# A change to a kernel

A Trainium2 kernel in raw Bass. Each change is traced through the code before it is run; then its result is given, and at the end why.

## The inputs

From the reference program:

~~~python
kernel_name = 'mk_adj_resnorm_d1_adj_r2_20b569'
_drawn_inputs = setup_inputs
def setup_inputs(seed: int=0):
    np.random.seed(seed)
    _w = jnp.asarray
    def _rec_inputs():
        import jax
        import jax.numpy as jnp
        _gk = jax.random.key(seed)
        x = 0.0002141 + 1 * jax.random.normal(jax.random.fold_in(_gk, 1), (8192, 128), jnp.float32)
        _a = jax.random.bernoulli(jax.random.fold_in(_gk, 2), 0.000976562, (8192, 8192))
        _a = jnp.logical_or(_a, jnp.swapaxes(_a, -1, -2))
        _a = jnp.logical_or(_a, jnp.eye(8192, dtype=bool))
        adj = _a.astype(jnp.int32)
        return (x, adj)
    x, adj = _rec_inputs()
    def _L0_gnn_setup():
        import jax, jax.numpy as jnp
        import numpy as np
        N, IN_DIM, OUT_DIM, K = (3072, 128, 32, 4)
        NEG_SLOPE = 0.2
        key = jax.random.key(seed)
        k1, k2, k3, k4 = jax.random.split(key, 4)
        h = jax.random.normal(k1, (N, IN_DIM), dtype=jnp.float32)
        adj = jax.random.randint(k2, (N, N), 0, 2, dtype=jnp.int32)
        W = jax.random.normal(k3, (OUT_DIM * K, IN_DIM), dtype=jnp.float32) * (1.414 / np.sqrt(IN_DIM))
        a = jax.random.normal(k4, (K, 2 * OUT_DIM), dtype=jnp.float32) * (1.414 / np.sqrt(OUT_DIM))
        return {'h': h, 'adj': adj, 'W': W, 'a': a}
    _L0_gnn_all = _L0_gnn_setup()
    _L0_gnn_in = {k: v for k, v in _L0_gnn_all.items() if k in ('W', 'a')}
    del _L0_gnn_all
    return {'x': x, 'adj': adj, 'L0_gnn_W': _L0_gnn_in['W'], 'L0_gnn_a': _L0_gnn_in['a']}
def setup_inputs(seed=0):
    import zlib
    import numpy as np
    out = dict(_drawn_inputs(seed))
    spreads = {}
    factors = {}
    for name, (base, spread) in spreads.items():
        noise = np.random.default_rng([zlib.crc32(name.encode()), seed]).standard_normal(out[name].shape)
        drawn = base * np.exp(spread * noise) if base else spread * noise
        out[name] = jnp.asarray(drawn.astype(out[name].dtype))
    for name, factor in factors.items():
        out[name] = (out[name] * factor).astype(out[name].dtype)
    return out
~~~

## The kernel

This version passes the check below.

~~~python
from contextlib import ExitStack
import concourse.bass as bass
from concourse import mybir
def gat_layernorm(nc, x, adj, W, a, out):
    fp32, bf16, fp16, i32 = mybir.dt.float32, mybir.dt.bfloat16, mybir.dt.float16, mybir.dt.int32
    u8, i8, fp8 = mybir.dt.uint8, mybir.dt.int8, mybir.dt.float8e4
    ALU = mybir.AluOpType
    ACT = mybir.ActivationFunctionType
    AX = mybir.AxisListType
    P = 128
    N, D_IN = x.shape
    HEADS, D_OUT = a.shape[0], a.shape[1] // 2
    D_ALL = HEADS * D_OUT
    SLOPE, EPS = 0.2, 1e-5
    STEEP = 2.0 ** 40
    EXPONENT_BITS = 0x7F800000
    TINY = 1e-37
    ONES = 0x01010101
    U, E = 2, 2
    IB = U * E
    ROWS = IB * P
    GROUPS = N // ROWS
    QUADS = N // ROWS
    JB = N // P
    TJ = 4
    NW = 4
    XT = N // ROWS
    NA = 4
    N8 = 2
    NS = 4
    NL = 2
    WORDS = ROWS * IB // 4
    HC = D_OUT + 1
    BP, FP = 3, 2
    BC, FC = BP * HC, FP * HC
    CH = BC + FC
    CHUNKS = IB * HEADS
    PER_BANK = 512 // CH
    BANKS = -(-CHUNKS // PER_BANK)
    USED = PER_BANK * CH
    PC = D_ALL + 2 * HEADS
    DVE_TILES = [(n, 3) for n in range(IB)] + [(3, 2), (3, 1)]
    POOL_TILES = []
    ACT_TILES = [(n, h) for n in range(IB) for h in range(HEADS) if (n, h) not in DVE_TILES + POOL_TILES]
    ctx = ExitStack()
    with ctx:
        def sb(name, shape, dt):
            return ctx.enter_context(nc.sbuf_tensor(name, shape, dt))
        def sem(name):
            return ctx.enter_context(nc.semaphore(name))
        G_words = sb("G", [P, JB, HEADS * BC], bf16)
        G = G_words[:, :, :].rearrange("p j (h s c) -> p j h s c", h=HEADS, s=BP)
        F = sb("F", [P, JB, HEADS, FP, HC], fp16)
        s_all = sb("s_all", [P, 2, HEADS, ROWS], fp32)
        adj_t = sb("adj_t", [P, NA, IB, ROWS], i32)
        edge = sb("edge", [P, N8, IB, ROWS], i8)
        step = sb("step", [P, NS, HEADS, WORDS], i32)
        rest = sb("rest", [P, NL, HEADS, WORDS], i32)
        xr = sb("xr", [P, 2, IB, D_IN], fp32)
        res, y = xr[:, 0], xr[:, 1]
        edge16 = edge[:, :, :, :].bitcast(bf16)
        step_u8, step_f8, rest_f8 = (
            t[:, :, :, :].bitcast(dt).rearrange("p n h (u i e) -> p n h u i e", u=U, e=E)
            for t, dt in ((step, u8), (step, fp8), (rest, fp8)))
        S_words = step[:, :, :, :].rearrange("p n h w -> p (n h w)").bitcast(fp32)
        w_sb, identf, proj = S_words[:, 0:D_IN], S_words[:, D_IN:D_IN + P], S_words[:, D_IN + P:D_IN + P + PC]
        a_blk = sb("a_blk", [P, 2 * HEADS], fp32)
        identb = sb("identb", [P, P], bf16)
        zeros = sb("zeros", [P, 2], bf16)
        s_row = S_words[0:HEADS, D_IN + P + PC:D_IN + P + PC + 2 * ROWS].rearrange("p (n r) -> p n r", n=2)
        sd = sb("sd", [P, JB, 2 * HEADS], fp32)
        d_steep, d_neg = sd[:, :, 0:HEADS], sd[:, :, HEADS:2 * HEADS]
        Bv, Fv = (s_all[:, 1, h, 0:JB * HEADS].rearrange("p (j h) -> p j h", h=HEADS) for h in range(2))
        alpha = sb("alpha", [P, JB, HEADS], fp32)
        beta = sb("beta", [P, JB, HEADS], fp32)
        d_part = sb("d_part", [P, HEADS], fp32)
        d_max = sb("d_max", [P, HEADS], fp32)
        wh_part = sb("wh_part", [P, 2 * XT], fp32)
        wh_big = sb("wh_big", [P, 2], fp32)
        sigma = sb("sigma", [P, 2], fp32)
        late = sb("late", [P, CHUNKS * CH], fp32)
        WIDE = TJ * HEADS * 2 * HC
        in_S = D_IN + P + PC + 2 * ROWS
        wide = [part.rearrange("p (t h k c) -> p t h k c", t=TJ, h=HEADS, k=2)
                for start, words in ((0, late), (in_S, S_words))
                for part in (words[:, start + n * WIDE:start + (n + 1) * WIDE] for n in range(NW // 2))]
        xT = late[:, 0:2 * ROWS].rearrange("p (n r) -> p n r", n=2)
        acc_sb = late[:, :].rearrange("p (k c) -> p k c", c=CH)
        rden = sb("rden", [P, IB, HEADS], fp32)
        stats = sb("stats", [P, IB, 6], fp32)
        mv = sb("mv", [P, IB, 2], fp32)
        rstd = sb("rstd", [P, IB], fp32)
        eps_t = sb("eps_t", [P, 1], fp32)
        half_t = sb("half_t", [P, IB], fp32)
        Wh = G_words[:, :, :].bitcast(fp32)[:, :, 0:D_ALL]
        bank = [ctx.enter_context(nc.psum_tensor(f"bank{n}", [P, 512], fp32)) for n in range(8)]
        acc, tr, sp = bank[0:BANKS], bank[BANKS:8], bank[BANKS - 2:BANKS]
        edgeT16 = [t[:, :].bitcast(bf16).rearrange("p (u i) -> p u i", u=U) for t in tr]
        edgeT = [t[:, :].bitcast(i32).unsqueeze(1).to_broadcast([P, HEADS, WORDS]) for t in tr]
        sT = nc.dram_tensor("sT_scratch", [HEADS, N], fp32, kind="Internal").ap()
        x_v = x.rearrange("(t u p e) f -> t p u e f", u=U, p=P, e=E)
        o_v = out.rearrange("(t u p e) f -> t p u e f", u=U, p=P, e=E)
        adj_v = adj.rearrange("(g u p e) (q n) -> g q p u e n", u=U, p=P, e=E, n=ROWS)
        sT_v = sT.rearrange("h (t n) -> t h n", n=ROWS)
        def blocks(t):
            return t.rearrange("p (u e) f -> p u e f", u=U)
        consts_set = sem("consts_set")
        w_loaded = sem("w_loaded")
        x_loaded = [sem(f"x_loaded{n}") for n in range(2)]
        xT_psum = sem("xT_psum")
        xT_copied = sem("xT_copied")
        wT_psum = sem("wT_psum")
        proj_set = sem("proj_set")
        wh_psum = sem("wh_psum")
        wh_copied = sem("wh_copied")
        s_copied = sem("s_copied")
        s_stored = sem("s_stored")
        s_loaded = [sem(f"s_loaded{n}") for n in range(2)]
        d_part_set = sem("d_part_set")
        d_max_set = sem("d_max_set")
        args_set = sem("args_set")
        exps_set = sem("exps_set")
        wide_set = sem("wide_set")
        part_set = sem("part_set")
        f_set = sem("f_set")
        rest1_set = sem("rest1_set")
        rest2_set = sem("rest2_set")
        adj_loaded = [sem(f"adj_loaded{n}") for n in range(NA)]
        edge_set = sem("edge_set")
        transposed = sem("transposed")
        act_compared = sem("act_compared")
        dve_compared = sem("dve_compared")
        pool_compared = sem("pool_compared")
        step_set = sem("step_set")
        step_taken = sem("step_taken")
        rest_set = sem("rest_set")
        rest_done = sem("rest_done")
        acc_done = sem("acc_done")
        acc_dve = sem("acc_dve")
        acc_act = sem("acc_act")
        res_loaded = sem("res_loaded")
        var_set = sem("var_set")
        rstd_set = sem("rstd_set")
        y_set = sem("y_set")
        stored = sem("stored")
        dve_chain = sem("dve_chain")
        def chunks_of(b):
            return min(PER_BANK, CHUNKS - b * PER_BANK)
        def quad_no(g, q):
            return g * QUADS + q
        def at(eng, n):
            return n if isinstance(n, int) else eng.snap(n)
        block = ctx.enter_context(nc.Block())
        LEAD = 4
        def done(n):
            return n + LEAD
        @block.sync
        def _(sync):
            sync.sem_inc(stored, 16 * LEAD)
            sync.sem_inc(s_stored, 16 * LEAD)
            sync.dma_start(w_sb, W[:, :]).then_inc(w_loaded, 16)
            sync.wait_ge(consts_set, 1)
            for h in range(HEADS):
                for side in range(2):
                    sync.dma_start(a_blk[h * D_OUT:(h + 1) * D_OUT, side * HEADS + h:side * HEADS + h + 1],
                                   a[h:h + 1, side * D_OUT:(side + 1) * D_OUT].rearrange("o n -> n o")
                                   ).then_inc(w_loaded, 16)
            def x_tile(t, n, waits):
                if waits:
                    sync.wait_ge(xT_psum, t - 1)
                sync.dma_start(blocks(xr[:, n]), x_v[t]).then_inc(x_loaded[n], 16)
            def s_store(t, n):
                sync.wait_ge(s_copied, done(t + 1))
                sync.dma_start(sT_v[t], s_row[:, n]).then_inc(s_stored, 16)
            x_tile(0, 0, False)
            x_tile(1, 1, False)
            with sync.Fori(0, XT // 2 - 1) as u:
                t = 2 * u
                for n in range(2):
                    x_tile(t + n + 2, n, True)
                    s_store(t + n, n)
            for n in range(2):
                s_store(XT - 2 + n, n)
            sync.wait_ge(s_stored, 16 * done(XT))
            def load_s(g, n):
                src = sT_v[g].unsqueeze(0).to_broadcast([P, HEADS, ROWS])
                sync.dma_start(s_all[:, n], src).then_inc(s_loaded[n], 16)
            def load_adj(g, q):
                sync.wait_ge(edge_set, done(at(sync, quad_no(g, q) - NA + 1)))
                for u in range(U):
                    sync.dma_start(adj_t[:, q % NA, u * E:(u + 1) * E], adj_v[g, q, :, u]).then_inc(adj_loaded[q % NA], 16)
            CLOSED = 13
            def group(g, n, first=False, last=False):
                for q in range(QUADS):
                    load_adj(g, q)
                    if q == CLOSED:
                        if first:
                            sync.wait_ge(part_set, done(3 * (JB // TJ)))
                        else:
                            sync.wait_ge(y_set, done(g))
                            sync.dma_start(o_v[g - 1], blocks(y)).then_inc(stored, 16)
                        if not last:
                            load_s(g + 1, 1 - n)
                        sync.dma_start(blocks(res), x_v[g]).then_inc(res_loaded, 16)
            load_s(0, 0)
            group(0, 0, first=True)
            with sync.Fori(0, GROUPS // 2 - 1) as u:
                g = 2 * u + 1
                group(g, 1)
                group(g + 1, 0)
            group(GROUPS - 1, 1, last=True)
            sync.wait_ge(y_set, done(GROUPS))
            sync.dma_start(o_v[GROUPS - 1], blocks(y)).then_inc(stored, 16)
            sync.wait_ge(stored, 16 * done(GROUPS))
        @block.gpsimd
        def _(pool):
            pool.sem_inc(edge_set, LEAD)
            nc.gpsimd.memset(a_blk[:, :], 0.0)
            nc.gpsimd.memset(zeros[:, :], 0.0)
            nc.gpsimd.memset(eps_t[:, :], EPS)
            nc.gpsimd.memset(half_t[:, :], -0.5)
            nc.gpsimd.memset(identb[:, :], 0.0)
            nc.gpsimd.memset(identf, 0.0).then_inc(consts_set, 1)
            pool.wait_ge(consts_set, 1)
            nc.gpsimd.affine_select(out=identb[:, :], in_=identb[:, :], compare_op=ALU.not_equal, fill=1.0,
                                    base=0, pattern=[[-1, P]], channel_multiplier=1).then_inc(consts_set, 1)
            nc.gpsimd.affine_select(out=identf, in_=identf, compare_op=ALU.not_equal, fill=1.0,
                                    base=0, pattern=[[-1, P]], channel_multiplier=1).then_inc(consts_set, 1)
            pool.wait_ge(d_part_set, 1)
            nc.gpsimd.partition_all_reduce(d_max[:, :], d_part[:, :], P, bass.bass_isa.ReduceOp.max).then_inc(d_max_set, 1)
            pool.wait_ge(d_part_set, 2)
            nc.gpsimd.partition_all_reduce(wh_big[:, 1:2], wh_big[:, 0:1], P, bass.bass_isa.ReduceOp.max).then_inc(d_max_set, 1)
            with pool.Fori(0, JB // TJ // NW) as u:
                m = NW * u
                for n in range(NW):
                    pool.wait_ge(part_set, done(3 * m + NW + n + 1))
                    nc.gpsimd.tensor_tensor(wide[n][:, :, :, 0], wide[n][:, :, :, 0], G[:, bass.ds((m + n) * TJ, TJ), :, 1, :],
                                            ALU.subtract).then_inc(rest2_set, 1)
            def take_edges(k):
                pool.wait_ge(adj_loaded[k % NA], 16 * U * (k // NA + 1))
                if k >= N8:
                    pool.wait_ge(transposed, k - N8 + 1)
                nc.gpsimd.tensor_scalar(edge[:, k % N8], adj_t[:, k % NA], 1.0, -1.0, ALU.min, ALU.max).then_inc(edge_set, 1)
            def inverse_deviation(g):
                pool.wait_ge(var_set, g + 1)
                nc.gpsimd.tensor_tensor(rstd[:, :], mv[:, :, 1], half_t[:, :], ALU.pow).then_inc(rstd_set, 1)
            for k in range(N8):
                take_edges(k)
            for g in range(GROUPS):
                if POOL_TILES:
                    pool.wait_ge(s_loaded[g % 2], 16 * (g // 2 + 1))
                for q in range(QUADS):
                    k = quad_no(g, q)
                    if POOL_TILES:
                        if k >= NS:
                            pool.wait_ge(rest_done, k - NS + 1)
                        for n, h in POOL_TILES:
                            last = nc.gpsimd.tensor_scalar(step_u8[:, k % NS, h, n // E, :, n % E], s_all[:, g % 2, h],
                                                           d_neg[:, q * IB + n, h:h + 1], None, ALU.is_ge)
                        last.then_inc(pool_compared, 1)
                    if k + N8 < GROUPS * QUADS:
                        if DVE_TILES:
                            pool.wait_ge(dve_compared, k + 1)
                        take_edges(k + N8)
                    if q == 9 and g > 0:
                        inverse_deviation(g - 1)
            inverse_deviation(GROUPS - 1)
        @block.scalar
        def _(act):
            for ready in (part_set, xT_copied, s_copied, acc_act):
                act.sem_inc(ready, LEAD)
            act.wait_ge(wT_psum, 1)
            nc.scalar.copy(proj, sp[0][:, 0:PC]).then_inc(proj_set, 1)
            with act.Fori(0, XT // 2) as u:
                t = 2 * u
                for n in range(2):
                    act.wait_ge(xT_psum, t + n + 1)
                    if n == 0:
                        act.wait_ge(wh_psum, done(t))
                    nc.scalar.copy(xT[:, n], tr[n][:, :]).then_inc(xT_copied, 1)
                for n in range(2):
                    act.wait_ge(wh_psum, done(t + n + 1))
                    act.wait_ge(s_stored, 16 * done(t))
                    nc.scalar.copy(s_row[:, n], sp[n][0:HEADS, :]).then_inc(s_copied, 1)
            act.wait_ge(args_set, 1)
            nc.scalar.activation(Bv[:, :, :], Bv[:, :, :], ACT.Exp)
            nc.scalar.activation(Fv[:, :, :], Fv[:, :, :], ACT.Exp, scale=SLOPE)
            nc.scalar.activation(alpha[:, :, :], alpha[:, :, :], ACT.Exp)
            nc.scalar.activation(beta[:, :, :], beta[:, :, :], ACT.Exp).then_inc(exps_set, 1)
            with act.Fori(0, JB // TJ // NW) as u:
                m = NW * u
                for part, ready in ((0, wide_set), (1, rest1_set), (2, rest2_set)):
                    for n in range(NW):
                        act.wait_ge(ready, m + n + 1)
                        blk = bass.ds((m + n) * TJ, TJ)
                        last = nc.scalar.copy(G[:, blk, :, part, :], wide[n][:, :, :, 0])
                        if part == 0:
                            last = nc.scalar.activation(F[:, blk, :, 0, :], wide[n][:, :, :, 1], ACT.Copy,
                                                        scale=sigma[:, 0:1])
                        last.then_inc(part_set, 1)
            act.wait_ge(part_set, done(3 * (JB // TJ)))
            act.wait_ge(f_set, JB // TJ)
            def take_sums(g):
                act.wait_ge(acc_done, g + 1)
                act.wait_ge(y_set, done(g))
                for b in range(BANKS // 2, BANKS):
                    n_ch = chunks_of(b)
                    nc.scalar.copy(late[:, b * USED:b * USED + n_ch * CH], acc[b][:, 0:n_ch * CH]).then_inc(acc_act, 1)
            def group(g, n, first=False):
                act.wait_ge(s_loaded[n], 8 * (g + 2 - n))
                for q in range(QUADS):
                    if not first or q >= NS:
                        act.wait_ge(rest_done, at(act, quad_no(g, q) - NS + 1))
                    for b, h in ACT_TILES:
                        last = nc.scalar.activation(step_u8[:, q % NS, h, b // E, :, b % E], s_all[:, n, h], ACT.Sigmoid,
                                                    scale=STEEP, bias=d_steep[:, q * IB + b, h:h + 1])
                    last.then_inc(act_compared, 1)
                    if q == 1 and not first:
                        take_sums(g - 1)
            group(0, 0, first=True)
            with act.Fori(0, GROUPS // 2 - 1) as u:
                g = 2 * u + 1
                group(g, 1)
                group(g + 1, 0)
            group(GROUPS - 1, 1)
            take_sums(GROUPS - 1)
        @block.vector
        def _(dve):
            links = [0]
            def link(ins):
                links[0] += 1
                ins.then_inc(dve_chain, 1)
                return links[0]
            for ready in (wh_copied, acc_dve, y_set):
                dve.sem_inc(ready, LEAD)
            with dve.Fori(0, XT // 2) as u:
                t = 2 * u
                for n in range(2):
                    dve.wait_ge(wh_psum, done(t + n + 1))
                    for half in range(2):
                        src = acc[2 * n + half][:, 0:2 * PC].rearrange("p (b c) -> p b c", b=2)
                        blk = bass.ds((t + n) * IB + 2 * half, 2)
                        nc.vector.tensor_copy(Wh[:, blk, :], src[:, :, 0:D_ALL])
                        nc.vector.tensor_reduce(wh_part[:, bass.ds(2 * (t + n) + half, 1)], src[:, :, 0:D_ALL], AX.XY,
                                                ALU.max, apply_absolute_value=True)
                        nc.vector.tensor_copy(sd[:, blk, :], src[:, :, D_ALL:PC]).then_inc(wh_copied, 1)
            dve.wait_ge(wh_copied, done(2 * XT))
            s_c, d_c = sd[:, :, 0:HEADS], sd[:, :, HEADS:2 * HEADS]
            nc.vector.tensor_reduce(d_part[:, :], d_c.rearrange("p j h -> p h j"), AX.X, ALU.max).then_inc(d_part_set, 1)
            dve.wait_ge(dve_chain, link(nc.vector.tensor_reduce(wh_big[:, 0:1], wh_part[:, :], AX.X, ALU.max)))
            nc.vector.tensor_scalar(wh_big[:, 0:1], wh_big[:, 0:1], 1.0, None, ALU.max).then_inc(d_part_set, 1)
            dve.wait_ge(d_max_set, 1)
            D_b = d_max[:, :].unsqueeze(1).to_broadcast([P, JB, HEADS])
            nc.vector.tensor_tensor(Bv[:, :, :], d_c, D_b, ALU.subtract)
            nc.vector.tensor_tensor(Fv[:, :, :], d_c, D_b, ALU.subtract)
            dve.wait_ge(dve_chain, link(nc.vector.tensor_tensor(alpha[:, :, :], s_c, D_b, ALU.add)))
            dve.wait_ge(dve_chain, link(nc.vector.scalar_tensor_tensor(
                beta[:, :, :], alpha[:, :, :], SLOPE, alpha[:, :, :], ALU.mult, ALU.max)))
            zs = late[:, 0:JB * HEADS].rearrange("p (j h) -> p j h", h=HEADS)
            dve.wait_ge(dve_chain, link(nc.vector.tensor_tensor(zs, alpha[:, :, :], beta[:, :, :], ALU.subtract)))
            dve.wait_ge(dve_chain, link(nc.vector.scalar_tensor_tensor(
                beta[:, :, :], alpha[:, :, :], SLOPE, beta[:, :, :], ALU.mult, ALU.subtract)))
            dve.wait_ge(dve_chain, link(nc.vector.tensor_scalar(d_steep, d_neg, STEEP, None, ALU.mult)))
            nc.vector.tensor_scalar(d_neg, d_neg, -1.0, None, ALU.mult)
            nc.vector.tensor_copy(alpha[:, :, :], zs).then_inc(args_set, 1)
            dve.wait_ge(d_max_set, 2)
            dve.wait_ge(dve_chain, link(nc.vector.tensor_scalar(
                sigma[:, 0:1].bitcast(i32), wh_big[:, 1:2].bitcast(i32), EXPONENT_BITS, None, ALU.bitwise_and)))
            dve.wait_ge(dve_chain, link(nc.vector.tensor_scalar(sigma[:, 1:2], sigma[:, 0:1], 2.0 ** -14, None, ALU.mult)))
            dve.wait_ge(dve_chain, link(nc.vector.reciprocal(sigma[:, 0:1], sigma[:, 1:2])))
            dve.wait_ge(exps_set, 1)
            nc.vector.tensor_scalar(beta[:, :, :], beta[:, :, :], sigma[:, 1:2], None, ALU.mult)
            def weigh(m, n):
                blk = bass.ds((m + n) * TJ, TJ)
                wh = Wh[:, blk, :].rearrange("p j (h c) -> p j h c", h=HEADS)
                for k, v in enumerate((Bv, Fv)):
                    vb = v[:, blk, :]
                    nc.vector.tensor_copy(wide[n][:, :, :, k, D_OUT], vb)
                    last = nc.vector.tensor_tensor(wide[n][:, :, :, k, 0:D_OUT], wh,
                                                   vb.unsqueeze(3).to_broadcast([P, TJ, HEADS, D_OUT]), ALU.mult)
                last.then_inc(wide_set, 1)
            dve.wait_ge(args_set, 1)
            with dve.Fori(0, JB // TJ // NW) as u:
                m = NW * u
                for n in range(NW):
                    dve.wait_ge(part_set, done(3 * m - NW + n + 1))
                    weigh(m, n)
                for n in range(NW):
                    dve.wait_ge(part_set, done(3 * m + n + 1))
                    blk = bass.ds((m + n) * TJ, TJ)
                    for t in range(TJ):
                        last = nc.vector.scalar_tensor_tensor(
                            F[:, (m + n) * TJ + t, :, 1, :], wide[n][:, t, :, 1], sigma[:, 0:1],
                            F[:, (m + n) * TJ + t, :, 0, :], ALU.mult, ALU.subtract)
                    last.then_inc(f_set, 1)
                    nc.vector.tensor_tensor(wide[n][:, :, :, 0], wide[n][:, :, :, 0], G[:, blk, :, 0, :],
                                            ALU.subtract).then_inc(rest1_set, 1)
            dve.wait_ge(part_set, done(3 * (JB // TJ)))
            dve.wait_ge(f_set, JB // TJ)
            def compare(g, q, n, waits=True):
                if DVE_TILES:
                    if q == 0:
                        dve.wait_ge(s_loaded[n], 8 * (g + 2 - n))
                    if waits:
                        dve.wait_ge(rest_done, at(dve, quad_no(g, q) - NS + 1))
                    for b, h in DVE_TILES:
                        last = nc.vector.tensor_scalar(step_u8[:, q % NS, h, b // E, :, b % E], s_all[:, n, h],
                                                       d_neg[:, q * IB + b, h:h + 1], None, ALU.is_ge)
                    last.then_inc(dve_compared, 1)
            def take_step(g, q):
                nth = at(dve, quad_no(g, q) + 1)
                dve.wait_ge(transposed, nth)
                dve.wait_ge(act_compared, nth)
                if POOL_TILES:
                    dve.wait_ge(pool_compared, nth)
                if DVE_TILES:
                    dve.wait_ge(dve_compared, nth)
                nc.vector.tensor_tensor(step[:, q % NS], step[:, q % NS], edgeT[q % 2],
                                        ALU.bitwise_and).then_inc(step_set, 1)
            def take_rest(g, q, waits=True):
                nth = at(dve, quad_no(g, q) + 1)
                dve.wait_ge(step_set, nth)
                if waits:
                    dve.wait_ge(rest_done, at(dve, quad_no(g, q) - NL + 1))
                nc.vector.scalar_tensor_tensor(rest[:, q % NL], step[:, q % NS], ONES, edgeT[q % 2],
                                               ALU.bitwise_xor, ALU.bitwise_and).then_inc(rest_set, 1)
            CHAIN0, CHAIN_STEP = links[0], 10
            def finish(g):
                got = [0]
                def then(ins):
                    got[0] += 1
                    ins.then_inc(dve_chain, 1)
                def wait_last():
                    dve.wait_ge(dve_chain, CHAIN0 + g * CHAIN_STEP + got[0])
                rows = bass.ds(g * IB, IB)
                def per_row(v, width):
                    return v.rearrange("p b h -> p (b h)").unsqueeze(2).to_broadcast([P, CHUNKS, width])
                top, low = acc_sb[:, :, 0:HC], acc_sb[:, :, BC:BC + HC]
                dve.wait_ge(acc_act, done((g + 1) * (BANKS - BANKS // 2)))
                dve.wait_ge(acc_dve, done((g + 1) * (BANKS // 2)))
                nc.vector.tensor_tensor(low, low, acc_sb[:, :, BC + HC:CH], ALU.add)
                then(nc.vector.tensor_tensor(top, top, acc_sb[:, :, HC:2 * HC], ALU.add))
                yield
                wait_last()
                then(nc.vector.tensor_tensor(top, top, acc_sb[:, :, 2 * HC:BC], ALU.add))
                yield
                wait_last()
                nc.vector.tensor_tensor(low, low, per_row(beta[:, rows, :], HC), ALU.mult)
                then(nc.vector.tensor_tensor(top, top, per_row(alpha[:, rows, :], HC), ALU.mult))
                yield
                wait_last()
                then(nc.vector.tensor_tensor(top, top, low, ALU.add))
                yield
                wait_last()
                then(nc.vector.tensor_scalar(rden[:, :, :], top[:, :, D_OUT].rearrange("p (b h) -> p b h", h=HEADS),
                                             TINY, None, ALU.max))
                yield
                wait_last()
                then(nc.vector.reciprocal(rden[:, :, :], rden[:, :, :]))
                yield
                wait_last()
                dve.wait_ge(stored, 16 * done(g))
                then(nc.vector.tensor_tensor(y.rearrange("p b (h c) -> p (b h) c", h=HEADS), top[:, :, 0:D_OUT],
                                             per_row(rden[:, :, :], D_OUT), ALU.mult))
                yield
                wait_last()
                dve.wait_ge(res_loaded, 16 * g + 16)
                then(nc.vector.tensor_tensor(y, y, res, ALU.add))
                yield
                wait_last()
                for b in range(IB):
                    last = nc.vector.bn_stats(stats[:, b], y[:, b])
                then(last)
                wait_last()
                yield
                for b in range(IB):
                    last = nc.vector.bn_aggr(mv[:, b], stats[:, b])
                then(last)
                yield
                wait_last()
                assert got[0] == CHAIN_STEP
                nc.vector.tensor_scalar(mv[:, :, 1], mv[:, :, 1], EPS, None, ALU.add).then_inc(var_set, 1)
                for _ in range(4):
                    yield
                dve.wait_ge(rstd_set, g + 1)
                for b in range(IB):
                    last = nc.vector.tensor_scalar(y[:, b], y[:, b], mv[:, b, 0:1], rstd[:, b:b + 1],
                                                   ALU.subtract, ALU.mult)
                last.then_inc(y_set, 1)
            def take_sums(g):
                dve.wait_ge(acc_done, g + 1)
                for b in range(BANKS // 2):
                    nc.vector.tensor_copy(late[:, b * USED:(b + 1) * USED], acc[b][:, 0:USED]).then_inc(acc_dve, 1)
            def group(g, n, first=False, last=False):
                closing = iter(()) if first else finish(g - 1)
                for q in range(QUADS):
                    take_step(g, q)
                    if q + 1 < QUADS:
                        compare(g, q + 1, n, waits=not first or q + 1 >= NS)
                    elif not last:
                        compare(g + 1, 0, 1 - n)
                    if q == 0 and not first:
                        take_sums(g - 1)
                    elif q > 0:
                        next(closing, None)
                    take_rest(g, q, waits=not first or q >= NL)
                    if q > 0:
                        next(closing, None)
                for _ in closing:
                    pass
            compare(0, 0, 0, waits=False)
            group(0, 0, first=True)
            with dve.Fori(0, GROUPS // 2 - 1) as u:
                g = 2 * u + 1
                group(g, 1)
                group(g + 1, 0)
            group(GROUPS - 1, 1, last=True)
            take_sums(GROUPS - 1)
            for _ in finish(GROUPS - 1):
                pass
        @block.tensor
        def _(pe):
            pe.sem_inc(wh_psum, LEAD)
            pe.wait_ge(consts_set, 3)
            pe.wait_ge(w_loaded, 16 * (1 + 2 * HEADS))
            nc.tensor.transpose(sp[0][:, 0:P], w_sb, identf)
            nc.tensor.matmul(sp[0][:, P:PC], w_sb, a_blk[:, :], start=True, stop=True).then_inc(wT_psum, 1)
            pe.wait_ge(proj_set, 1)
            with pe.Fori(0, XT // 2) as u:
                t = 2 * u
                for n in range(2):
                    pe.wait_ge(x_loaded[n], 8 * t + 16)
                    pe.wait_ge(xT_copied, done(t))
                    for b in range(IB):
                        last = nc.tensor.transpose(tr[n][:, b * P:(b + 1) * P], xr[:, n, b], identf)
                    last.then_inc(xT_psum, 1)
                for n in range(2):
                    pe.wait_ge(xT_copied, done(t + n + 1))
                    if n == 0:
                        pe.wait_ge(wh_copied, done(2 * t))
                        pe.wait_ge(s_copied, done(t))
                    for b in range(IB):
                        nc.tensor.matmul(acc[2 * n + b // 2][:, (b % 2) * PC:(b % 2 + 1) * PC],
                                         xT[:, n, b * P:(b + 1) * P], proj, start=True, stop=True)
                    nc.tensor.matmul(sp[n][0:HEADS, :], proj[:, D_ALL:D_ALL + HEADS], xT[:, n],
                                     start=True, stop=True).then_inc(wh_psum, 1)
            def transpose_edges(q):
                for u in range(U):
                    for b in range(IB):
                        last = nc.tensor.transpose(edgeT16[q % 2][:, u, b * P:(b + 1) * P],
                                                   edge16[:, q % N8, b, u * P:(u + 1) * P], identb[:, :])
                last.then_inc(transposed, 1)
            def add_quad(q, matrix, values, width, first):
                for n in range(IB):
                    for h in range(HEADS):
                        for b in range(IB):
                            c = b * HEADS + h
                            col = c % PER_BANK * CH + first
                            last = nc.tensor.matmul(acc[c // PER_BANK][:, col:col + width],
                                                    matrix[:, h, n // E, b * P:(b + 1) * P, n % E],
                                                    values[:, q * IB + n, h].rearrange("p s c -> p (s c)"),
                                                    start=False, stop=False, skip_group_check=True)
                return last
            def open_sums(g):
                pe.wait_ge(acc_dve, done(g * (BANKS // 2)))
                pe.wait_ge(acc_act, done(g * (BANKS - BANKS // 2)))
                for b in range(BANKS):
                    nc.tensor.matmul(acc[b][:, USED:USED + 2], identb[:, :], zeros[:, :], start=True, stop=False,
                                     skip_group_check=True)
            def close_sums():
                for b in range(BANKS):
                    last = nc.tensor.matmul(acc[b][:, USED:USED + 2], identb[:, :], zeros[:, :], start=False, stop=True,
                                            skip_group_check=True)
                last.then_inc(acc_done, 1)
            def group(g, last=False):
                open_sums(g)
                for q in range(QUADS):
                    k = quad_no(g, q)
                    pe.wait_ge(step_set, at(pe, k + 1))
                    pe.sem_inc(step_taken, 1)
                    add_quad(q, step_f8[:, q % NS], G, BC, 0)
                    pe.wait_ge(rest_set, at(pe, k + 1))
                    if q + 2 < QUADS or not last:
                        pe.wait_ge(edge_set, done(at(pe, k + 3)))
                        transpose_edges(q + 2)
                    else:
                        pe.sem_inc(step_taken, 1)
                    add_quad(q, rest_f8[:, q % NL], F, FC, BC).then_inc(rest_done, 1)
                close_sums()
            pe.wait_ge(s_copied, done(XT))
            for k in range(2):
                pe.wait_ge(edge_set, done(k + 1))
                transpose_edges(k)
            pe.wait_ge(part_set, done(3 * (JB // TJ)))
            pe.wait_ge(f_set, JB // TJ)
            with pe.Fori(0, GROUPS - 1) as g:
                group(g)
            group(GROUPS - 1, last=True)
_INS = ["x", "adj", "L0_gnn_W", "L0_gnn_a"]
def kernel(**inputs):
    import numpy as np
    import concourse.bacc as bacc
    from concourse.bass_utils import run_bass_kernel_spmd
    nc = bacc.Bacc("TRN2", target_bir_lowering=False, num_devices=1)
    arrays, args = {}, []
    for name in _INS:
        v = np.ascontiguousarray(inputs[name])
        arrays[f"in_{name}"] = v
        args.append(nc.dram_tensor(f"in_{name}", v.shape, mybir.dt.from_np(v.dtype), kind="ExternalInput").ap())
    shape = inputs["x"].shape
    args.append(nc.dram_tensor("out", shape, mybir.dt.float32, kind="ExternalOutput").ap())
    gat_layernorm(nc, *args)
    r = run_bass_kernel_spmd(nc, [arrays], core_ids=[0])
    return r.results[0]["out"]
~~~

## The check

Each version is built for the chip and then run in the instruction-level simulator with its race detector on. The run must end, and the outputs must be finite and agree with the reference within bounds. A version can fail by a data race, a semaphore race, a deadlock, NaN or inf, wrong values, a read of memory that it has not written, or a refusal by the build. The simulator fills memory that was never written with NaN and refuses most reads of bytes that still belong to an earlier tile.

## Change 1, to the kernel above

~~~diff
--- before.py
+++ after.py
@@ -39,8 +39,8 @@
     BANKS = -(-CHUNKS // PER_BANK)
     USED = PER_BANK * CH
     PC = D_ALL + 2 * HEADS
-    DVE_TILES = [(n, 3) for n in range(IB)] + [(3, 2), (3, 1)]
-    POOL_TILES = []
+    DVE_TILES = [(n, 3) for n in range(IB)]
+    POOL_TILES = [(3, 2), (2, 2), (3, 1), (2, 1)]
     ACT_TILES = [(n, h) for n in range(IB) for h in range(HEADS) if (n, h) not in DVE_TILES + POOL_TILES]
     ctx = ExitStack()
     with ctx:
@@ -256,7 +256,7 @@
                             pool.wait_ge(rest_done, k - NS + 1)
                         for n, h in POOL_TILES:
                             last = nc.gpsimd.tensor_scalar(step_u8[:, k % NS, h, n // E, :, n % E], s_all[:, g % 2, h],
-                                                           d_neg[:, q * IB + n, h:h + 1], None, ALU.is_ge)
+                                                           STEEP, d_steep[:, q * IB + n, h:h + 1], ALU.mult, ALU.add)
                         last.then_inc(pool_compared, 1)
                     if k + N8 < GROUPS * QUADS:
                         if DVE_TILES:
@@ -415,8 +415,8 @@
                     dve.wait_ge(pool_compared, nth)
                 if DVE_TILES:
                     dve.wait_ge(dve_compared, nth)
-                nc.vector.tensor_tensor(step[:, q % NS], step[:, q % NS], edgeT[q % 2],
-                                        ALU.bitwise_and).then_inc(step_set, 1)
+                nc.vector.scalar_tensor_tensor(step[:, q % NS], edgeT[q % 2], ONES, step[:, q % NS],
+                                               ALU.bitwise_and, ALU.bitwise_and).then_inc(step_set, 1)
             def take_rest(g, q, waits=True):
                 nth = at(dve, quad_no(g, q) + 1)
                 dve.wait_ge(step_set, nth)
~~~

### Trace

1. Hunks.
   - Tile lists: DVE keeps `(n, 3)`. Pool gets `(3, 2), (2, 2), (3, 1), (2, 1)` and ACT gets the other eight. The `if POOL_TILES` branches wake up: Pool waits on `s_loaded` and `rest_done`, writes `step_u8`, and increments `pool_compared`, on which `take_step` waits.
   - Pool's compare becomes `s_all * STEEP + d_steep`, written as u8.
   - `take_step` becomes `(edgeT & ONES) & step`.

2. Sizes. ROWS = 512, N = 8192, so GROUPS = QUADS = 16. WORDS = 512*4/4 = 512, and `step` has 4*4*512 = 8192 words per partition. Slot 0 is words 0..2047, with h=1 at 512..1023 and h=2 at 1024..1535. All four Pool tiles have n//E = 1, the upper half of a head: words 768..1023 for h=1 and 1280..1535 for h=2. Bytes n%E = 0 and 1 interleave, but both belong to Pool, so no word is shared with ACT or DVE.

3. Operands of the third hunk. `edgeT` is the only PSUM input and `step` is in SBUF; the Trainium skill warns only against two PSUM tensor inputs on VectorE. `take_rest` has the same form. Edge bytes are 0 or 1 after min 1 and max -1, so the extra mask does not alter them. Legal.

4. Is the new value right? A positive argument is about 1e12 and must become a u8 with its low bit set: saturation to 255 gives 255 & 1 = 1, and negatives must give 0. The Trainium skill does not say how GpSimd converts out-of-range values to uint8, so this stays open.

5. Are `s_all` and `d_steep` ready? Pool waits `s_loaded[g % 2]` at 16*(g//2+1): 16 for g=0 and 1, 32 for g=2, matching one DMA per slot use. `d_steep` is written before `args_set`; ACT's exponentials and later `part_set` follow it, and Pool waited on `part_set`. Overwriting a slot in `load_s(g + 1, 1 - n)` follows `y_set`, which follows all sums of g-1 and hence `pool_compared`. Ordered.

6. Can the waits lock? At k=9 Pool needs `rest_done` 6, then `dve_compared` 10, then edges for quad 11. DVE issues `compare` of quad 9 inside q=8 before the closing step that waits on `rstd_set`, so Pool reaches `inverse_deviation`. At k=255 no edges remain to take. No cycle appears.

7. Steady state reuse: for k >= 4, `pool.wait_ge(rest_done, k - NS + 1)` covers slot k%4, since the PE's rest matmul comes after both its step matmul and `take_rest`. For k = 0..3 no such wait exists. What else lives in those bytes?

8. `S_words` is the same memory as `step`. PC = 136, so in_S = 128+128+136+1024 = 1416. WIDE = 4*4*2*33 = 1056. Thus `wide[2]` is words 1416..2471 and `wide[3]` is 2472..3527. Pool's k=0 tiles `(3, 2)` and `(2, 2)` write 1280..1535, overlapping `wide[2]` in 1416..1535. Those words hold t=0, h=0 and part of h=1, including the k=0 halves.

9. Who still reads them? In the last setup trip m=12, ACT's part 2 waits `rest2_set` 12+2+1 = 15 and runs `nc.scalar.copy(G[:, blk, :, part, :], wide[n][:, :, :, 0])` on `wide[2]`. Its completion is `part_set` done(36+8+3) = done(47).

10. What does Pool await before its k=0 write? In that trip its last wait is `done(3 * m + NW + n + 1)` with n=3, i.e. done(44): part 1 finished, nothing of part 2. Then `take_edges(0)` and `take_edges(1)` wait only on `adj_loaded`, which sync issues without waiting for `part_set`. Then `s_loaded[0]` >= 16 comes from `load_s(0, 0)`, issued after `s_stored` only. ACT and DVE each have `wait_ge(part_set, done(3 * (JB // TJ)))` before the main loop; Pool has none. Its own `rest2_set` increment starts ACT's read but does not wait for its end.

11. Does another path close it? DVE's read of `wide[2]` for F precedes `rest1_set`, hence done(44), so that reader is ordered. Pool's first wait on `dve_compared` >= 1, which does imply done(48), comes after the k=0 writes and so protects only k=1 onward. ACT's part-2 read against Pool's k=0 write remains unordered. The two `take_edges` in between make a real collision less likely, but duration is not an order.

12. Weighing: the overlap of Pool's first `step_u8` write with ACT's last read of `wide[2]` stands on every schedule as two accesses with no semaphore chain. The u8 conversion is only a possible wrong value, met later. The race detector is expected to report the data race first.

Verdict before the run: it fails with a data race (chance of passing: 7 in 100).

### Result

The version failed with a data race.

~~~text
RaceCondition: Single-core race (core 0)
WRITE(step) without proper synchronization with prior op READ(step) which is Activation instruction #100, but this WRITE is only synchronized with Activation instructions through #97.
Prior Instruction I-3301 : ACT TensorCopy out=[dt.bfloat16@G_set:R[Activation_tmp_3306][[25344, 128], [99, 16], [1, 33]]] in=[dt.float32@step_set+1416:[[8192, 128], [66, 16], [1, 33]]]  update:S[part_set]++1
Current Instruction I-785 :  PL TensorScalarPtr wait:S[s_loaded0]>=16 out=[dt.uint8@step_set+5121:[[32768, 128], [2, 512]]] in=[dt.float32@s_all_set+1024:[[4096, 128], [1, 512]], 1099511627776, dt.float32@sd_set+26:[[512, 128], [1, 1]]] op0=AluOpType.mult reverse0=False op1=AluOpType.add reverse1=False apply_transpose=False is_tensor_scalar_addr=False is_scalar_tensor_tensor=False is_tensor_tensor_scan=False negate_second_output=False 
~~~

## Trying a fix

Step 10 found this fault. Prior I-3301 is ACT's part-2 copy out of `wide[2]` (offset 1416), incrementing `part_set`; current I-785 is Pool's k=0 `step_u8` write, byte 5121, tile `(3, 2)`, waiting only on `s_loaded0`. Pool must await the last `part_set` count before its first compare, as ACT and DVE do.

~~~diff
--- before.py
+++ after.py
@@ -247,4 +247,5 @@
             for k in range(N8):
                 take_edges(k)
+            pool.wait_ge(part_set, done(3 * (JB // TJ)))
             for g in range(GROUPS):
                 if POOL_TILES:
~~~

`part_set` reaches done(48) only when ACT's final part-2 copy has completed, which also covers `wide[3]` for the k=1 write. ACT's last copies depend on `rest2_set` increments that Pool issued before this wait, so no cycle forms. Two edge tiles are taken earlier still. The fault possibly hidden is the u8 conversion: about 1e12 must saturate to an odd byte and negatives to 0. That is the main remaining doubt. Chance of passing: 77 in 100.

The patched version passed the check.

The run confirms that the added `part_set` wait removes the race and, in the simulator, that the `ALU.mult`, `ALU.add` compare gives acceptable values; the patched version was not run on a chip. The patch cures the fault and keeps the whole change. It gives up overlap between Pool's k=0 compare and the final copy from `wide[3]`. The try says that Pool must await the last `part_set` count, but done(47) would be enough for k=0. For k=1, Pool's wait for `dve_compared` at 1 already comes before the write, and DVE raises that count only after its own wait for done(48).

## Why change 1 failed

The deciding rule, from the Trainium skill's overview, is that engines run in parallel and synchronise only through semaphores. Before the change, `POOL_TILES` was empty, so Pool wrote no `step_u8`, while ACT and DVE each waited for `done(3 * (JB // TJ))` before their compares. On a chip the failing version could therefore store a damaged `G`, though the collision depends on timing (not run).

The trace in hindsight. The forecast was right, and steps 8 to 10 decided it.

Step 6 is false in "At k=9 Pool needs `rest_done` 6 ... so Pool reaches `inverse_deviation`". The guard is `q == 9 and g > 0`, so the first such place is k = 25, with `rest_done` 22, `dve_compared` 26 and edges for quad 27. The absence of a cycle still stands, and the patched version ended.

Step 4's open doubt about u8 conversion is settled for this check in the simulator, since the patched version keeps that compare and passes; for the chip it stays open.

To carry over. When a tile list hands an engine its first writes to a buffer that setup data aliases, check that its first write to them is ordered after every setup reader of those bytes, by its own wait or through a chain of semaphores. A wait that only another engine makes does not cover the last read unless this engine then waits for something that follows it, and neither does its own wait for an earlier pass.
